# DLRM top: embedding lookups, pairwise feature dot products, three-layer MLP

A Trainium2 kernel in raw Bass, and a series of changes to it. Each change is traced through the code, then its result is given.

The batch is handled in four tiles of 128 samples, and every engine except gpsimd, which loops over the gathers tile by tile, walks the same list `plan` of lookup, transpose, gram and layer steps. Tables outside `small`, and those of `small[first_half:]` for the first half of the batch, are gathered by indirect DMA into `feat` and transposed on the tensor engine; the 1000-row tables in `small` are loaded through a three-slot ring `whole`, split into `hi` and `lo`, and looked up for half the batch at a time by one-hot matmuls. Both paths land in `featT`, a ring of `FR = 3` tile blocks, from which the grams are multiplied, copied to `z` and packed by DMA into `zT` for the MLP. The scalar and vector engines make the one-hots and copy PSUM out. Counting semaphores alone order the engines, each wait naming the count that must have been reached.

## The inputs

The reference program's inputs, by name, type and shape:

~~~text
r_bottom_output: float32 [512, 128]
ids: int32 [512, 26]
tbl_0: float32 [125000, 128]
tbl_1: float32 [12500, 128]
tbl_2: float32 [1000, 128]
tbl_3: float32 [12500, 128]
tbl_4: float32 [12500, 128]
tbl_5: float32 [1000, 128]
tbl_6: float32 [12500, 128]
tbl_7: float32 [12500, 128]
tbl_8: float32 [1250, 128]
tbl_9: float32 [1000, 128]
tbl_10: float32 [12500, 128]
tbl_11: float32 [1000, 128]
tbl_12: float32 [1250, 128]
tbl_13: float32 [1000, 128]
tbl_14: float32 [1250, 128]
tbl_15: float32 [12500, 128]
tbl_16: float32 [1250, 128]
tbl_17: float32 [12500, 128]
tbl_18: float32 [1000, 128]
tbl_19: float32 [1250, 128]
tbl_20: float32 [1000, 128]
tbl_21: float32 [1250, 128]
tbl_22: float32 [1000, 128]
tbl_23: float32 [1000, 128]
tbl_24: float32 [1250, 128]
tbl_25: float32 [1250, 128]
W_top1: float32 [479, 512]
b_top1: float32 [512]
W_top2: float32 [512, 256]
b_top2: float32 [256]
W_top3: float32 [256, 1]
~~~

## The kernel

This version passes the check below.

~~~python
from contextlib import ExitStack
import concourse.bass as bass
from concourse import mybir
FP32 = mybir.dt.float32
FP32R = mybir.dt.float32r
INT32 = mybir.dt.int32
ALU = mybir.AluOpType
ACT = mybir.ActivationFunctionType
def feature_slots(small, first_half, F):
    always = [f for f in range(1, F) if f not in small]
    return [0] + always + small[first_half:] + small[:first_half]
def triangle(F, CH):
    rows = [F - 1 - CH * m for m in range(F // CH)]
    return rows, [sum(rows[:m]) for m in range(len(rows))]
def dlrm_program(nc, bottom_t, ids, ids_t, tables, small, first_half, w1_pairs, w1_bottom, b1, W2, b2, W3, y_out):
    P = 128
    D, B = bottom_t.shape
    TABLES = len(tables)
    F = TABLES + 1
    TILES = B // P
    FS = 32
    GS = P // FS
    GROUPS = P // GS
    H1, H2 = W2.shape
    N1, N2 = H1 // P, H2 // P
    NR = 8
    Q = tables[small[0] - 1].shape[0] // NR
    assert all(tables[f - 1].shape[0] == NR * Q for f in small)
    HB = B // 2
    TH = TILES // 2
    lookups = [(0, j) for j in range(first_half)] + [(1, j) for j in range(len(small))]
    LK = len(lookups)
    half_done = [first_half - 1, LK - 1]
    def splits(q):
        return lookups[q][1] not in [j for _, j in lookups[:q]]
    def by_act(q):
        return 1 + q % 2 if splits(q) else 2
    def chunks_a(q):
        return sum(by_act(i) for i in range(q))
    def chunks_v(q):
        return NR * q - chunks_a(q)
    RA, RV = 6, 14
    RI = 5
    slots = feature_slots(small, first_half, F)
    slot_of = {f: s for s, f in enumerate(slots)}
    TU = 4
    def gathered(t):
        return slots[1:F - (first_half if t < TH else len(small))]
    def xunits(t):
        g = gathered(t)
        return [g[i:i + TU] for i in range(0, len(g), TU)]
    place = {f: k for k, f in enumerate(gathered(0))}
    GB = 4
    GU = 2 * GB
    NG = GROUPS // GU
    last = TILES - 1
    FR = 3
    CH = 3
    rows, first_row = triangle(F, CH)
    KZ = sum(rows)
    PACKS = len(rows)
    WEIGHTS = 6
    def xposes(t, u0=0, u1=F):
        return [("xpose", t, u) for u in range(u0, min(u1, len(xunits(t))))]
    def grams(t):
        return [("gram", NG * t + v) for v in range(NG)]
    def smalls(q0, q1):
        return [("small", q) for q in range(q0, q1)]
    def woven(steps, others, start=0):
        out = []
        others = list(others)
        for n, x in enumerate(steps[:-1]):
            out.append(x)
            if n >= start and others:
                out.append(others.pop(0))
        return out + others + steps[-1:]
    def named(text):
        kinds = {"s": "small", "g": "gram", "a": "layer 1", "b": "layer 2", "c": "layer 3"}
        return [("xpose", int(w[1]), int(w[2])) if w[0] == "x" else (kinds[w[0]], int(w[1:])) for w in text.split()]
    plan = named("""s0 s1 s2 x00 s3 x01 s4 x02 s5 x03 s6 x04
g0 g1 x10 g2 g3 x11 s7 s8 x12 s9 s10 x13 a0 s11 x14 b0 g4 x20 c0 s12 g5 s13 g6 x21 g7 s14 x22 x23 x24
g8 g9 x30 g10 g11 a1 x31 b1 x32 c1 x33 x34 g12 g13 g14 g15 a2 b2 c2 a3 b3 c3""")
    xsteps = [x for x in plan if x[0] in ("small", "xpose")]
    def copier(x):
        return "dve" if x[0] == "xpose" and x[1] and x[2] % 2 else "act"
    def copies_by(engine, x):
        return sum(copier(y) == engine for y in xsteps[:xsteps.index(x) + 1])
    def fills(x):
        return sum(y[0] != "small" for y in xsteps[:xsteps.index(x) + 1])
    ctx = ExitStack()
    with ctx:
        def sb(name, shape, dt=FP32):
            return ctx.enter_context(nc.sbuf_tensor(name, shape, dt))
        def pb(name, shape):
            return ctx.enter_context(nc.psum_tensor(name, shape, FP32))
        def sem(name):
            return ctx.enter_context(nc.semaphore(name))
        idx = sb("idx", [P, TILES, TABLES], INT32)
        ident = sb("ident", [P, P])
        row_int = sb("row_int", [P, NR], INT32)
        row = sb("row", [P, NR])
        minus_row = sb("minus_row", [P, NR])
        feat = sb("feat", [P, 2, len(gathered(0)), D])
        whole = sb("whole", [Q, 3, NR, D])
        hi = sb("hi", [Q, len(small), NR, D], FP32R)
        lo = sb("lo", [Q, len(small), NR, D], FP32R)
        ids_all = sb("ids_all", [Q, RI, HB], INT32)
        distance = sb("distance", [Q, HB])
        onehot_a = sb("onehot_a", [Q, RA, HB], FP32R)
        onehot_v = sb("onehot_v", [Q, RV, HB], FP32R)
        featT = sb("featT", [D, FR * P, FS])
        bottomT = sb("bottomT", [D, B])
        z = sb("z", [F, F, P])
        zT = sb("zT", [P, 2, CH, P])
        w1z = sb("w1z", [KZ, CH, H1])
        w1b = sb("w1b", [D, H1])
        w2 = sb("w2", [P, N1, H2])
        w3 = sb("w3", [P, N2])
        b1c = sb("b1c", [P, N1])
        b2c = sb("b2c", [P, N2])
        h1 = sb("h1", [P, N1, P])
        h2 = sb("h2", [P, N2, P])
        y = sb("y", [1, B])
        psX = [pb(f"psX{i}", [P, TU, P]) for i in range(2)]
        psG = [pb(f"psG{i}", [P, 2, 512]) for i in range(2)]
        psL = [pb(f"psL{i}", [P, 4, P]) for i in range(2)]
        idx_in = sem("idx_in")
        bottom_in = sem("bottom_in")
        rows_in = [[sem(f"rows_in_{t}_{u}") for u in range(len(xunits(t)))] for t in range(TILES)]
        whole_in = [sem(f"whole_in_{i}") for i in range(3)]
        ids_in = [sem(f"ids_in_{i}") for i in range(RI)]
        weights_in = sem("weights_in")
        ident_zeroed = sem("ident_zeroed")
        ident_made = sem("ident_made")
        row_numbered = sem("row_numbered")
        row_made = sem("row_made")
        pads_zeroed = sem("pads_zeroed")
        hi_made = sem("hi_made")
        lo_made = sem("lo_made")
        distance_made = sem("distance_made")
        onehot_a_made = sem("onehot_a_made")
        onehot_v_made = sem("onehot_v_made")
        onehot_a_used = sem("onehot_a_used")
        onehot_v_used = sem("onehot_v_used")
        xfilled = sem("xfilled")
        xcopied_a = sem("xcopied_a")
        xcopied_v = sem("xcopied_v")
        gram_done = sem("gram_done")
        zcopied_a = sem("zcopied_a")
        zcopied_v = sem("zcopied_v")
        packed = [sem(f"packed_{i}") for i in range(2)]
        packed_by_pool = sem("packed_by_pool")
        l1_done = sem("l1_done")
        h1_a = sem("h1_a")
        h1_v = sem("h1_v")
        l2_done = sem("l2_done")
        h2_a = sem("h2_a")
        h2_v = sem("h2_v")
        l3_done = sem("l3_done")
        y_made = sem("y_made")
        y_out_done = sem("y_out_done")
        xcopied = {"act": xcopied_a, "dve": xcopied_v}
        block = ctx.enter_context(nc.Block())
        def gram_block(n, s):
            v = psG[n % 2][FS * s:FS * s + F, :, 0:GB * GS * F]
            return v.rearrange("i k (g s j) -> i s j k g", g=GB, s=GS)[:, s]
        def z_block(n, s):
            b0 = GS * GU * (n % NG)
            v = z[:, :, b0:b0 + GS * GU].rearrange("i j (k g s) -> i s j k g", k=2, s=GS)
            return v[:, s]
        def tileT(t):
            b0 = P * ((t + 1) % FR)
            return featT[:, b0:b0 + P, :]
        def pack(eng, t, m, done):
            eng.dma_start(zT[first_row[m]:first_row[m] + rows[m], t % 2, :, :],
                          z[CH * m + 1:F, CH * m:CH * m + CH, :]).then_inc(done, 16)
        POOL_PACKS = 3
        @block.sync
        def _(sp):
            def load_ids(q):
                h, j = lookups[q]
                if q >= RI:
                    sp.wait_ge(onehot_a_made, chunks_a(q - RI + 1))
                    sp.wait_ge(onehot_v_made, chunks_v(q - RI + 1))
                sp.dma_start(ids_all[:, q % RI], ids_t[small[j] - 1:small[j], HB * h:HB * (h + 1)].to_broadcast([Q, HB])
                             ).then_inc(ids_in[q % RI], 16)
            def load_small(j):
                if j >= 3:
                    sp.wait_ge(lo_made, j - 2)
                sp.dma_start(whole[:, j % 3], tables[small[j] - 1].rearrange("(q r) d -> q r d", r=NR)
                             ).then_inc(whole_in[j % 3], 16)
            sp.dma_start(idx[:], ids.rearrange("(t p) f -> p t f", p=P)).then_inc(idx_in, 16)
            for j in range(2):
                load_ids(j)
                load_small(j)
            load_small(2)
            for q in range(2, RI):
                load_ids(q)
            sp.dma_start(bottomT[:], bottom_t).then_inc(bottom_in, 16)
            WEIGHT_LOADS = [
                (w1z[:], w1_pairs.rearrange("(c p) n -> p c n", c=CH)),
                (w1b[:], w1_bottom),
                (w2[:], W2.rearrange("(k p) n -> p k n", p=P)),
                (w3[:], W3.rearrange("(k p) o -> p (k o)", p=P)),
                (b1c[:], b1.rearrange("(k p) -> p k", p=P)),
                (b2c[:], b2.rearrange("(k p) -> p k", p=P)),
            ]
            WEIGHTS_AFTER = first_half - 3
            def pack_tile(t):
                sp.wait_ge(zcopied_a, 2 * NG * (t + 1))
                sp.wait_ge(zcopied_v, 2 * NG * (t + 1))
                if t >= 2:
                    sp.wait_ge(l1_done, N1 * (t - 1))
                for m in range(POOL_PACKS if t == last else 0, PACKS):
                    pack(sp, t, m, packed[t % 2])
            for kind, *at in plan:
                if kind == "small":
                    q = at[0]
                    if q + 3 < LK and splits(q + 3):
                        load_small(lookups[q + 3][1])
                    if q + RI < LK:
                        load_ids(q + RI)
                    if q == WEIGHTS_AFTER:
                        with nc.allow_non_contiguous_dma(reason="a bias or a weight column over partitions"):
                            for dst, src in WEIGHT_LOADS:
                                sp.dma_start(dst, src).then_inc(weights_in, 16)
                elif kind == "gram" and at[0] % NG == NG - 1:
                    pack_tile(at[0] // NG)
            sp.wait_ge(y_made, TILES)
            sp.dma_start(y_out.rearrange("b o -> o b"), y[0:1, :]).then_inc(y_out_done, 16)
            sp.wait_ge(y_out_done, 16)
        @block.gpsimd
        def _(pool):
            nc.gpsimd.memset(ident[:], 0.0).then_inc(ident_zeroed, 1)
            nc.gpsimd.iota(row_int[:], pattern=[[1, NR]], base=0, channel_multiplier=NR).then_inc(row_numbered, 1)
            pool.wait_ge(ident_zeroed, 1)
            nc.gpsimd.affine_select(out=ident[:], in_=ident[:], compare_op=ALU.not_equal, fill=1.0, base=0,
                                    pattern=[[-1, P]], channel_multiplier=1).then_inc(ident_made, 1)
            pool.wait_ge(idx_in, 16)
            for t in range(TILES):
                for u, unit in enumerate(xunits(t)):
                    if t >= 2:
                        pool.wait_ge(xfilled, fills(("xpose", t - 2, u)))
                    for f in unit:
                        nc.gpsimd.indirect_dma_start(
                            feat[:, t % 2, place[f], :], None, tables[f - 1],
                            bass.IndirectOffsetOnAxis(idx[:, t, f - 1:f], 0)).then_inc(rows_in[t][u], 16)
            pool.wait_ge(zcopied_a, 2 * NG * TILES)
            pool.wait_ge(zcopied_v, 2 * NG * TILES)
            pool.wait_ge(l1_done, N1 * (last - 1))
            for m in range(POOL_PACKS):
                pack(pool, last, m, packed_by_pool)
        @block.tensor
        def _(pe):
            def x_free(n):
                if n >= 2:
                    before = xsteps[n - 2]
                    pe.wait_ge(xcopied[copier(before)], copies_by(copier(before), before))
            def look_up(n, q):
                x_free(n)
                h, j = lookups[q]
                pe.wait_ge(hi_made, j + 1)
                pe.wait_ge(lo_made, j + 1)
                out = psX[n % 2][:, 0:TH, :].rearrange("d t b -> d (t b)")
                ca = by_act(q)
                for r in range(ca):
                    k = chunks_a(q) + r
                    pe.wait_ge(onehot_a_made, k + 1)
                    nc.tensor.matmul(out, hi[:, j, r, :], onehot_a[:, k % RA, :], start=(r == 0), stop=False)
                    nc.tensor.matmul(out, lo[:, j, r, :], onehot_a[:, k % RA, :], start=False, stop=False
                                     ).then_inc(onehot_a_used, 1)
                for r in range(ca, NR):
                    k = chunks_v(q) + r - ca
                    pe.wait_ge(onehot_v_made, k + 1)
                    nc.tensor.matmul(out, hi[:, j, r, :], onehot_v[:, k % RV, :], start=False, stop=False)
                    nc.tensor.matmul(out, lo[:, j, r, :], onehot_v[:, k % RV, :], start=False,
                                     stop=(r == NR - 1)).then_inc(onehot_v_used, 1)
            def transpose(n, t, u):
                x_free(n)
                pe.wait_ge(rows_in[t][u], 16 * len(xunits(t)[u]))
                for k, f in enumerate(xunits(t)[u]):
                    done = nc.tensor.transpose(psX[n % 2][:, k, :], feat[:, t % 2, place[f], :], ident[:])
                done.then_inc(xfilled, 1)
            def gram(n):
                t, v = n // NG, n % NG
                if v == 0:
                    newest = ("xpose", t, len(xunits(t)) - 1)
                    pe.wait_ge(xcopied_a, max(copies_by("act", newest),
                                              copies_by("act", ("small", half_done[t // TH]))))
                    if copies_by("dve", newest):
                        pe.wait_ge(xcopied_v, copies_by("dve", newest))
                if n == 0:
                    pe.wait_ge(pads_zeroed, 1)
                if n >= 2:
                    pe.wait_ge(zcopied_a, 2 * (n - 1))
                    pe.wait_ge(zcopied_v, 2 * (n - 1))
                for g in range(GU):
                    b = GS * (GU * v + g)
                    four = tileT(t)[:, b:b + GS, :]
                    done = nc.tensor.matmul(psG[n % 2][:, g // GB, (g % GB) * GS * F:(g % GB + 1) * GS * F],
                                            four.rearrange("d s f -> d (s f)"), four[:, :, 0:F],
                                            start=True, stop=True)
                done.then_inc(gram_done, 1)
            def layer_1(t):
                if t == 0:
                    pe.wait_ge(weights_in, 16 * WEIGHTS)
                if t >= 1:
                    pe.wait_ge(h2_v, t)
                    pe.wait_ge(y_made, t)
                mine = POOL_PACKS if t == last else 0
                pe.wait_ge(packed[t % 2], 16 * (PACKS * (t // 2 + 1) - mine))
                if mine:
                    pe.wait_ge(packed_by_pool, 16 * mine)
                h1_read = (h1_a, h1_v)
                for o in range(N1):
                    if o >= 2:
                        pe.wait_ge(h1_read[o % 2], 2 * t + o // 2)
                    out = psL[o % 2][:, o // 2, :]
                    for c in range(CH):
                        nc.tensor.matmul(out, w1z[:, c, P * o:P * (o + 1)], zT[0:KZ, t % 2, c, :],
                                         start=(c == 0), stop=False)
                    nc.tensor.matmul(out, w1b[:, P * o:P * (o + 1)], bottomT[:, P * t:P * (t + 1)],
                                     start=False, stop=True).then_inc(l1_done, 1)
            def layer_2(t):
                pe.wait_ge(h1_a, 2 * (t + 1))
                for o in range(N2):
                    for c in range(N1):
                        if (o, c) == (0, N1 - 1):
                            pe.wait_ge(h1_v, 2 * (t + 1))
                        elif (o, c) == (0, 1):
                            pe.wait_ge(h1_v, 2 * t + 1)
                        done = nc.tensor.matmul(psL[o][:, 2, :], w2[:, c, P * o:P * (o + 1)],
                                                h1[:, c, :], start=(c == 0), stop=(c == N1 - 1))
                    done.then_inc(l2_done, 1)
            def layer_3(t):
                for c, ready in enumerate((h2_a, h2_v)):
                    pe.wait_ge(ready, t + 1)
                    done = nc.tensor.matmul(psL[0][0:1, 3, :], w3[:, c:c + 1], h2[:, c, :],
                                            start=(c == 0), stop=(c == N2 - 1))
                done.then_inc(l3_done, 1)
            pe.wait_ge(ident_made, 1)
            for kind, *at in plan:
                if kind == "small":
                    look_up(xsteps.index((kind, *at)), *at)
                elif kind == "xpose":
                    transpose(xsteps.index((kind, *at)), *at)
                elif kind == "gram":
                    gram(*at)
                elif kind == "layer 1":
                    layer_1(*at)
                elif kind == "layer 2":
                    layer_2(*at)
                else:
                    layer_3(*at)
        def copy_rows(eng_copy, t, u):
            k, s0 = len(xunits(t)[u]), slot_of[xunits(t)[u][0]]
            n = xsteps.index(("xpose", t, u))
            return eng_copy(tileT(t)[:, :, s0:s0 + k],
                            psX[n % 2][:, 0:k, :].rearrange("d f b -> d b f"))
        @block.scalar
        def _(act):
            def split_high(j):
                act.wait_ge(whole_in[j % 3], 16 * (j // 3 + 1))
                nc.scalar.activation(hi[:, j], whole[:, j % 3], ACT.Copy).then_inc(hi_made, 1)
            def make_onehot(q):
                act.wait_ge(ids_in[q % RI], 16 * (q // RI + 1))
                for r in range(by_act(q)):
                    k = chunks_a(q) + r
                    if k:
                        act.wait_ge(onehot_a_made, k)
                    nc.scalar.activation(distance[:], ids_all[:, q % RI], ACT.Abs,
                                         bias=minus_row[0:Q, r:r + 1]).then_inc(distance_made, 1)
                    act.wait_ge(distance_made, k + 1)
                    if k >= RA:
                        act.wait_ge(onehot_a_used, k - RA + 1)
                    nc.scalar.activation(onehot_a[:, k % RA, :], distance[:], ACT.Relu, bias=1.0,
                                         scale=-1.0).then_inc(onehot_a_made, 1)
            def copy_looked_up(q):
                h, j = lookups[q]
                n = xsteps.index(("small", q))
                act.wait_ge(onehot_v_used, chunks_v(q + 1))
                t = TH * h
                if j == 0 and t + TH > FR:
                    act.wait_ge(gram_done, NG * (t + TH - FR))
                b0 = P * ((t + 1) % FR)
                nc.scalar.activation(featT[:, b0:b0 + HB, slot_of[small[j]]],
                                     psX[n % 2][:, 0:TH, :].rearrange("d t b -> d (t b)"),
                                     ACT.Copy).then_inc(xcopied_a, 1)
            def copy_transposed(t, u):
                n = xsteps.index(("xpose", t, u))
                act.wait_ge(xfilled, fills(("xpose", t, u)))
                if u == 0:
                    act.wait_ge(bottom_in, 16)
                    nc.scalar.activation(tileT(t)[:, :, slot_of[0]], bottomT[:, P * t:P * (t + 1)], ACT.Copy)
                copy_rows(lambda out, in_: nc.scalar.activation(out, in_, ACT.Copy), t, u).then_inc(xcopied_a, 1)
            def copy_gram(n):
                t = n // NG
                if t and n % NG == 0:
                    act.wait_ge(packed[(t - 1) % 2], 16 * PACKS * ((t + 1) // 2))
                act.wait_ge(gram_done, n + 1)
                for s in (0, 1):
                    nc.scalar.activation(z_block(n, s), gram_block(n, s), ACT.Copy).then_inc(zcopied_a, 1)
            def layer_1(t):
                if t == 0:
                    act.wait_ge(weights_in, 16 * WEIGHTS)
                for o in (0, 2):
                    act.wait_ge(l1_done, N1 * t + o + 1)
                    nc.scalar.activation(h1[:, o, :], psL[0][:, o // 2, :], ACT.Relu,
                                         bias=b1c[:, o:o + 1]).then_inc(h1_a, 1)
            def layer_2(t):
                act.wait_ge(l2_done, N2 * t + 1)
                nc.scalar.activation(h2[:, 0, :], psL[0][:, 2, :], ACT.Relu, bias=b2c[:, 0:1]).then_inc(h2_a, 1)
            def layer_3(t):
                act.wait_ge(l3_done, t + 1)
                nc.scalar.activation(y[0:1, P * t:P * (t + 1)], psL[0][0:1, 3, :], ACT.Copy).then_inc(y_made, 1)
            split_high(0)
            act.wait_ge(row_made, 2)
            make_onehot(0)
            split_high(1)
            make_onehot(1)
            for kind, *at in plan:
                if kind == "small":
                    q, = at
                    if q + 2 < LK and splits(q + 2):
                        split_high(lookups[q + 2][1])
                    if q + 2 < LK:
                        make_onehot(q + 2)
                    copy_looked_up(q)
                elif kind == "xpose":
                    if copier((kind, *at)) == "act":
                        copy_transposed(*at)
                elif kind == "gram":
                    copy_gram(*at)
                elif kind == "layer 1":
                    layer_1(*at)
                elif kind == "layer 2":
                    layer_2(*at)
                else:
                    layer_3(*at)
        @block.vector
        def _(dve):
            def split_low(j):
                dve.wait_ge(hi_made, j + 1)
                nc.vector.tensor_tensor(lo[:, j], whole[:, j % 3], hi[:, j], ALU.subtract).then_inc(lo_made, 1)
            def make_onehot(q, chunks):
                dve.wait_ge(ids_in[q % RI], 16 * (q // RI + 1))
                for r in chunks:
                    k = chunks_v(q) + r - by_act(q)
                    if k >= RV:
                        dve.wait_ge(onehot_v_used, k - RV + 1)
                    nc.vector.tensor_scalar(onehot_v[:, k % RV, :], ids_all[:, q % RI], row[0:Q, r:r + 1],
                                            None, ALU.is_equal).then_inc(onehot_v_made, 1)
            def prepare(q):
                if splits(q) and q:
                    split_low(lookups[q][1])
                make_onehot(q, range(by_act(q), NR))
                if q == 0:
                    split_low(0)
            def copy_transposed(t, u):
                dve.wait_ge(xfilled, fills(("xpose", t, u)))
                copy_rows(nc.vector.tensor_copy, t, u).then_inc(xcopied_v, 1)
            def copy_gram(n):
                t = n // NG
                if t and n % NG == 0:
                    dve.wait_ge(packed[(t - 1) % 2], 16 * PACKS * ((t + 1) // 2))
                dve.wait_ge(gram_done, n + 1)
                for s in (2, 3):
                    nc.vector.tensor_copy(z_block(n, s), gram_block(n, s)).then_inc(zcopied_v, 1)
            def layer_1(t):
                if t == 0:
                    dve.wait_ge(weights_in, 16 * WEIGHTS)
                for o in (1, 3):
                    dve.wait_ge(l1_done, N1 * t + o + 1)
                    nc.vector.tensor_scalar(h1[:, o, :], psL[1][:, o // 2, :], b1c[:, o:o + 1], 0.0,
                                            ALU.add, ALU.max).then_inc(h1_v, 1)
            def layer_2(t):
                dve.wait_ge(l2_done, N2 * t + 2)
                nc.vector.tensor_scalar(h2[:, 1, :], psL[1][:, 2, :], b2c[:, 1:2], 0.0,
                                        ALU.add, ALU.max).then_inc(h2_v, 1)
            dve.wait_ge(row_numbered, 1)
            nc.vector.tensor_copy(row[:], row_int[:]).then_inc(row_made, 1)
            dve.wait_ge(row_made, 1)
            nc.vector.tensor_scalar(minus_row[:], row[:], -1.0, None, ALU.mult).then_inc(row_made, 1)
            nc.vector.memset(featT[:, :, F:FS], 0.0).then_inc(pads_zeroed, 1)
            prepare(0)
            for kind, *at in plan:
                if kind == "small":
                    if at[0] + 1 < LK:
                        prepare(at[0] + 1)
                elif kind == "xpose":
                    if copier((kind, *at)) == "dve":
                        copy_transposed(*at)
                elif kind == "gram":
                    copy_gram(*at)
                elif kind == "layer 1":
                    layer_1(*at)
                elif kind == "layer 2":
                    layer_2(*at)
def kernel(**inputs):
    import numpy as _np
    import concourse.bacc as _bacc
    from concourse import mybir as _mybir
    from concourse.bass_utils import run_bass_kernel_spmd as _run
    nc = _bacc.Bacc("TRN2", target_bir_lowering=False, num_devices=1)
    F = 1 + inputs["ids"].shape[1]
    table_names = [f"tbl_{i}" for i in range(F - 1)]
    small = [f for f in range(1, F) if inputs[table_names[f - 1]].shape[0] == 1000][:8]
    first_half = 7
    W1 = _np.asarray(inputs["W_top1"])
    slots, CH = feature_slots(small, first_half, F), 3
    rows, first_row = triangle(F, CH)
    w1_pairs = _np.zeros((CH, sum(rows), W1.shape[1]), W1.dtype)
    for i in range(F):
        for j in range(i + 1, F):
            f, g = sorted((slots[i], slots[j]))
            pair = f * (F - 1) - f * (f - 1) // 2 + g - f - 1
            w1_pairs[i % CH, first_row[i // CH] + j - (CH * (i // CH) + 1)] = W1[pair]
    laid_out = {
        "bottom_t": _np.asarray(inputs["r_bottom_output"]).T,
        "ids": inputs["ids"],
        "ids_t": _np.asarray(inputs["ids"]).T,
        "w1_pairs": w1_pairs.reshape(-1, W1.shape[1]),
        "w1_bottom": W1[F * (F - 1) // 2:],
        "b1": inputs["b_top1"], "W2": inputs["W_top2"], "b2": inputs["b_top2"], "W3": inputs["W_top3"],
        **{name: inputs[name] for name in table_names},
    }
    arrays, args = {}, {}
    for name, value in laid_out.items():
        a = _np.ascontiguousarray(value)
        arrays[f"in_{name}"] = a
        args[name] = nc.dram_tensor(f"in_{name}", a.shape, _mybir.dt.from_np(a.dtype), kind="ExternalInput").ap()
    y = nc.dram_tensor("out_y", (inputs["ids"].shape[0], 1), _mybir.dt.float32, kind="ExternalOutput").ap()
    dlrm_program(nc, args["bottom_t"], args["ids"], args["ids_t"], [args[n] for n in table_names], small, first_half,
                 args["w1_pairs"], args["w1_bottom"], args["b1"], args["W2"], args["b2"], args["W3"], y)
    r = _run(nc, [arrays], core_ids=[0])
    return r.results[0]["out_y"]
~~~

## The check

Each version is built for the chip and then run in the instruction-level simulator with its race detector on. The run must end, and the outputs must be finite and agree with the reference within bounds. A version can fail by a data race (a PSUM bank conflict among them), a semaphore race, a deadlock, NaN or inf, wrong values, a read of memory that it has not written, or a refusal by the build. The simulator fills memory that was never written with NaN and refuses most reads of bytes that still belong to an earlier tile.

## Change 1, to the kernel above

~~~diff
--- before.py
+++ after.py
@@ -26,9 +26,11 @@
     NR = 8
     Q = tables[small[0] - 1].shape[0] // NR
     assert all(tables[f - 1].shape[0] == NR * Q for f in small)
+    PLAIN = 2
     HB = B // 2
     TH = TILES // 2
-    lookups = [(0, j) for j in range(first_half)] + [(1, j) for j in range(len(small))]
+    lookups = [(0, j) for j in range(first_half)]
+    lookups += [(1, j) for j in (*range(PLAIN, len(small)), *range(PLAIN))]
     LK = len(lookups)
     half_done = [first_half - 1, LK - 1]
     def splits(q):
@@ -39,8 +41,8 @@
         return sum(by_act(i) for i in range(q))
     def chunks_v(q):
         return NR * q - chunks_a(q)
-    RA, RV = 6, 14
-    RI = 5
+    RA, RV = 4, 8
+    RI = 4
     slots = feature_slots(small, first_half, F)
     slot_of = {f: s for s, f in enumerate(slots)}
     TU = 4
@@ -77,9 +79,10 @@
     def named(text):
         kinds = {"s": "small", "g": "gram", "a": "layer 1", "b": "layer 2", "c": "layer 3"}
         return [("xpose", int(w[1]), int(w[2])) if w[0] == "x" else (kinds[w[0]], int(w[1:])) for w in text.split()]
-    plan = named("""s0 s1 s2 x00 s3 x01 s4 x02 s5 x03 s6 x04
-g0 g1 x10 g2 g3 x11 s7 s8 x12 s9 s10 x13 a0 s11 x14 b0 g4 x20 c0 s12 g5 s13 g6 x21 g7 s14 x22 x23 x24
-g8 g9 x30 g10 g11 a1 x31 b1 x32 c1 x33 x34 g12 g13 g14 g15 a2 b2 c2 a3 b3 c3""")
+    plan = woven(smalls(0, first_half), xposes(0), 2)
+    plan += woven(grams(0), xposes(1, 0, 2))
+    plan += named("s7 x12 s8 x13 s9 x14 a0 g4 s10 g5 s11 x20 g6 s12 b0 g7 s13 x21 s14 x22 c0 s15 x23 x24")
+    plan += named("g8 x30 g9 x31 g10 g11 a1 x32 b1 x33 c1 x34 g12 g13 g14 g15 a2 b2 c2 a3 b3 c3")
     xsteps = [x for x in plan if x[0] in ("small", "xpose")]
     def copier(x):
         return "dve" if x[0] == "xpose" and x[1] and x[2] % 2 else "act"
@@ -191,8 +194,8 @@
                              ).then_inc(whole_in[j % 3], 16)
             sp.dma_start(idx[:], ids.rearrange("(t p) f -> p t f", p=P)).then_inc(idx_in, 16)
             for j in range(2):
+                load_small(j)
                 load_ids(j)
-                load_small(j)
             load_small(2)
             for q in range(2, RI):
                 load_ids(q)
@@ -205,7 +208,6 @@
                 (b1c[:], b1.rearrange("(k p) -> p k", p=P)),
                 (b2c[:], b2.rearrange("(k p) -> p k", p=P)),
             ]
-            WEIGHTS_AFTER = first_half - 3
             def pack_tile(t):
                 sp.wait_ge(zcopied_a, 2 * NG * (t + 1))
                 sp.wait_ge(zcopied_v, 2 * NG * (t + 1))
@@ -220,10 +222,9 @@
                         load_small(lookups[q + 3][1])
                     if q + RI < LK:
                         load_ids(q + RI)
-                    if q == WEIGHTS_AFTER:
+                    if q < WEIGHTS:
                         with nc.allow_non_contiguous_dma(reason="a bias or a weight column over partitions"):
-                            for dst, src in WEIGHT_LOADS:
-                                sp.dma_start(dst, src).then_inc(weights_in, 16)
+                            sp.dma_start(*WEIGHT_LOADS[q]).then_inc(weights_in, 16)
                 elif kind == "gram" and at[0] % NG == NG - 1:
                     pack_tile(at[0] // NG)
             sp.wait_ge(y_made, TILES)
@@ -417,14 +418,13 @@
             act.wait_ge(row_made, 2)
             make_onehot(0)
             split_high(1)
-            make_onehot(1)
             for kind, *at in plan:
                 if kind == "small":
                     q, = at
                     if q + 2 < LK and splits(q + 2):
                         split_high(lookups[q + 2][1])
-                    if q + 2 < LK:
-                        make_onehot(q + 2)
+                    if q + 1 < LK:
+                        make_onehot(q + 1)
                     copy_looked_up(q)
                 elif kind == "xpose":
                     if copier((kind, *at)) == "act":
@@ -451,11 +451,9 @@
                     nc.vector.tensor_scalar(onehot_v[:, k % RV, :], ids_all[:, q % RI], row[0:Q, r:r + 1],
                                             None, ALU.is_equal).then_inc(onehot_v_made, 1)
             def prepare(q):
-                if splits(q) and q:
+                if splits(q):
                     split_low(lookups[q][1])
                 make_onehot(q, range(by_act(q), NR))
-                if q == 0:
-                    split_low(0)
             def copy_transposed(t, u):
                 dve.wait_ge(xfilled, fills(("xpose", t, u)))
                 copy_rows(nc.vector.tensor_copy, t, u).then_inc(xcopied_v, 1)
@@ -504,7 +502,7 @@
     nc = _bacc.Bacc("TRN2", target_bir_lowering=False, num_devices=1)
     F = 1 + inputs["ids"].shape[1]
     table_names = [f"tbl_{i}" for i in range(F - 1)]
-    small = [f for f in range(1, F) if inputs[table_names[f - 1]].shape[0] == 1000][:8]
+    small = [f for f in range(1, F) if inputs[table_names[f - 1]].shape[0] == 1000]
     first_half = 7
     W1 = _np.asarray(inputs["W_top1"])
     slots, CH = feature_slots(small, first_half, F), 3
~~~

The change splits every 1000-row table, reorders the second half's lookups to begin at table 2, shrinks the one-hot and id rings, and rewrites `plan` and the weight loading. Two things are to be checked: whether the first second-half write into `featT` follows tile 0's grams although `copy_looked_up` waits on `gram_done` only at `j == 0`, and whether the rings of `RA`, `RV` and `RI` slots never deadlock.

`tileT` puts tile t in block `(t + 1) % FR`, so tiles 0 and 3 share block 1. Lookup 7, with j = 2, writes blocks 0 and 1 and has no `gram_done` wait of its own. `woven` yields g0 x10 g1 x11 g2 g3, and s7 follows. The scalar engine has then passed `act.wait_ge(gram_done, n + 1)` for n = 3. Each gram increments once, on the last of its 8 matmuls, and the Trainium skill's TensorE page has matmuls complete in program order. A count of 4 therefore means that all 32 reads of tile 0 are over.

`by_act` gives at most 2 scalar chunks per lookup, so `make_onehot(q + 1)` at step q, with `RA = 4`, reuses only slots of lookups before q. The vector engine makes at most 7 per lookup; with `RV = 8`, `prepare(q + 1)` needs uses by lookups up to q. Lookup q itself consumes only one-hots made by step q - 1. `load_ids(q + RI)` waits for those same one-hots, and its ids are needed at step q + 3. No wait points forward in `plan`.

Verdict: it passes the check.

Result: the version passed the check.

## Change 2, on top of change 1

~~~diff
--- before.py
+++ after.py
@@ -26,11 +26,9 @@
     NR = 8
     Q = tables[small[0] - 1].shape[0] // NR
     assert all(tables[f - 1].shape[0] == NR * Q for f in small)
-    PLAIN = 2
     HB = B // 2
     TH = TILES // 2
-    lookups = [(0, j) for j in range(first_half)]
-    lookups += [(1, j) for j in (*range(PLAIN, len(small)), *range(PLAIN))]
+    lookups = [(0, j) for j in range(first_half)] + [(1, j) for j in range(len(small))]
     LK = len(lookups)
     half_done = [first_half - 1, LK - 1]
     def splits(q):
@@ -81,7 +79,7 @@
         return [("xpose", int(w[1]), int(w[2])) if w[0] == "x" else (kinds[w[0]], int(w[1:])) for w in text.split()]
     plan = woven(smalls(0, first_half), xposes(0), 2)
     plan += woven(grams(0), xposes(1, 0, 2))
-    plan += named("s7 x12 s8 x13 s9 x14 a0 g4 s10 g5 s11 x20 g6 s12 b0 g7 s13 x21 s14 x22 c0 s15 x23 x24")
+    plan += named("s6 x12 s7 x13 s8 a0 s9 b0 x14 c0 g4 s10 g5 s11 x20 g6 s12 g7 s13 x21 x22 s14 x23 x24")
     plan += named("g8 x30 g9 x31 g10 g11 a1 x32 b1 x33 c1 x34 g12 g13 g14 g15 a2 b2 c2 a3 b3 c3")
     xsteps = [x for x in plan if x[0] in ("small", "xpose")]
     def copier(x):
@@ -208,6 +206,7 @@
                 (b1c[:], b1.rearrange("(k p) -> p k", p=P)),
                 (b2c[:], b2.rearrange("(k p) -> p k", p=P)),
             ]
+            WEIGHTS_AFTER = first_half - 3
             def pack_tile(t):
                 sp.wait_ge(zcopied_a, 2 * NG * (t + 1))
                 sp.wait_ge(zcopied_v, 2 * NG * (t + 1))
@@ -222,9 +221,10 @@
                         load_small(lookups[q + 3][1])
                     if q + RI < LK:
                         load_ids(q + RI)
-                    if q < WEIGHTS:
+                    if q == WEIGHTS_AFTER:
                         with nc.allow_non_contiguous_dma(reason="a bias or a weight column over partitions"):
-                            sp.dma_start(*WEIGHT_LOADS[q]).then_inc(weights_in, 16)
+                            for dst, src in WEIGHT_LOADS:
+                                sp.dma_start(dst, src).then_inc(weights_in, 16)
                 elif kind == "gram" and at[0] % NG == NG - 1:
                     pack_tile(at[0] // NG)
             sp.wait_ge(y_made, TILES)
@@ -503,7 +503,7 @@
     F = 1 + inputs["ids"].shape[1]
     table_names = [f"tbl_{i}" for i in range(F - 1)]
     small = [f for f in range(1, F) if inputs[table_names[f - 1]].shape[0] == 1000]
-    first_half = 7
+    first_half = 6
     W1 = _np.asarray(inputs["W_top1"])
     slots, CH = feature_slots(small, first_half, F), 3
     rows, first_row = triangle(F, CH)
~~~

The change moves one lookup out of the first half by setting `first_half` to 6, restores ascending table order in the second half, and issues all weight loads at one step. Two things are to be checked: whether every `featT` slot a gram reads is filled by its gather or lookup first, and whether `load_small` refills each `whole` slot after `lo_made` releases it and before `split_high` needs it.

Five units per tile fit only 27 features: 20 gathered for tiles 0 and 1, 17 for tiles 2 and 3. Slots 1 to 20 and 21 to 26 are then covered by gathers and six lookups in the first half, slots 1 to 17 and 18 to 26 by gathers and nine lookups in the second; slot 0 comes from `bottomT` at u = 0. `gram` waits at v = 0 on the copies through the last unit and through `half_done`, which is lookup 5 or 14. These are 11 scalar copies for g0, 18 scalar and 2 vector for g4, 26 and 4 for g8, 29 and 6 for g12, and each of those steps stands earlier in `plan`.

Tables 3, 4 and 5 load at s0, s1 and s2 after `lo_made` 1, 2 and 3, produced by `prepare(0)` to `prepare(2)`. Tables 6, 7 and 8 load at s9, s10 and s11; they need `lo_made` 4, 5 and 6, and six splits were finished by `prepare(5)` at s4. For these three, `split_high` runs one lookup step after the load and waits for 48, the sum of that slot's three loads.

Verdict: it passes the check.

Result: the version passed the check.

## Change 3, on top of change 1

~~~diff
--- before.py
+++ after.py
@@ -26,11 +26,9 @@
     NR = 8
     Q = tables[small[0] - 1].shape[0] // NR
     assert all(tables[f - 1].shape[0] == NR * Q for f in small)
-    PLAIN = 2
     HB = B // 2
     TH = TILES // 2
-    lookups = [(0, j) for j in range(first_half)]
-    lookups += [(1, j) for j in (*range(PLAIN, len(small)), *range(PLAIN))]
+    lookups = [(0, j) for j in range(first_half)] + [(1, j) for j in range(len(small))]
     LK = len(lookups)
     half_done = [first_half - 1, LK - 1]
     def splits(q):
~~~

The change puts the second half's lookups back in ascending table order, so tables 7 and 8 are first used by the last two lookups. Two things are to be checked: whether `load_small`, `split_high` and `split_low` for those tables run early enough in the unchanged `plan` that no engine deadlocks, and whether the `gram_done` wait at `j == 0` precedes every second-half write to tile 0's part of `featT`.

Lookups 14 and 15 are now the first with j = 7 and j = 8. The sync engine calls `load_small(7)` at s11 and `load_small(8)` at s12, needing `lo_made` 5 and 6 when seven low parts exist since `prepare(6)` at s5. Both precede g7, where `pack_tile(1)` makes that engine wait for copies. `split_high(7)` and `split_high(8)` run at s12 and s13 and wait for 48 on `whole_in[1]` and `whole_in[2]`, three loads each. `split_low` follows at s13 and s14 after `hi_made` 8 and 9, and the matmuls of s14 and s15 take the results. Each wait is fed by an earlier step, so no circle closes.

Lookup 7 has j = 0 and t = 2, so `t + TH > FR` is 4 > 3 and the scalar engine waits for `gram_done` to reach 4, one increment per gram of tile 0. Lookups 8 to 15 are copied later on that engine. Tile 3's transposes also write block 1: the scalar ones come later still, and x31 and x33 run on the vector engine after its own `dve.wait_ge(gram_done, n + 1)` for g3.

Verdict: it passes the check.

Result: the version passed the check.

## Change 4, to the kernel above

~~~diff
--- before.py
+++ after.py
@@ -26,9 +26,11 @@
     NR = 8
     Q = tables[small[0] - 1].shape[0] // NR
     assert all(tables[f - 1].shape[0] == NR * Q for f in small)
+    PLAIN = 2
     HB = B // 2
     TH = TILES // 2
-    lookups = [(0, j) for j in range(first_half)] + [(1, j) for j in range(len(small))]
+    lookups = [(0, j) for j in range(first_half)]
+    lookups += [(1, j) for j in (*range(PLAIN, len(small)), *range(PLAIN))]
     LK = len(lookups)
     half_done = [first_half - 1, LK - 1]
     def splits(q):
~~~

The change reorders the second half's lookups so that they start at table 2 and end with tables 0 and 1. Two things are to be checked: whether table 7, now first used at lookup 12, still passes through `whole`, `hi` and `lo` in the order the semaphore counts assume, and whether lookup 7 writes `featT` only after tile 0's grams, with the `gram_done` wait tied to `j == 0`.

Table 7 sits in `whole` slot 7 % 3 = 1, last held by table 4. At s9, `splits(12)` holds and `load_small(7)` waits for `lo_made` 5, which covers tables 0 to 4; `prepare(6)` at s5 has already brought the count to 7. At s10 `split_high(7)` waits for 48 on `whole_in[1]`, the loads of tables 1, 4 and 7, and raises `hi_made` to 8. At s11 `prepare(12)` waits for that 8 and raises `lo_made` to 8, which lookup 12 needs. Tables are still split in the order 0 to 7, so the waits of `j + 1` by lookups 7 to 11 ask for 3 to 7, and those of lookups 13 and 14 for 1 and 2, all reached.

Lookup 7 has j = 2 and skips the wait in `copy_looked_up`. It writes blocks 0 and 1, and block 1 was tile 0's. The plan reads `g2 g3 x11 s7`, and `copy_gram(3)` on the scalar engine waits for `gram_done` 4. That same engine issues the lookup's copy afterwards, so tile 0's four grams have finished reading.

Verdict: it passes the check.

Result: the version passed the check.

## Change 5, on top of change 2

~~~diff
--- before.py
+++ after.py
@@ -26,9 +26,11 @@
     NR = 8
     Q = tables[small[0] - 1].shape[0] // NR
     assert all(tables[f - 1].shape[0] == NR * Q for f in small)
+    PLAIN = 2
     HB = B // 2
     TH = TILES // 2
-    lookups = [(0, j) for j in range(first_half)] + [(1, j) for j in range(len(small))]
+    lookups = [(0, j) for j in range(first_half)]
+    lookups += [(1, j) for j in (*range(PLAIN, len(small)), *range(PLAIN))]
     LK = len(lookups)
     half_done = [first_half - 1, LK - 1]
     def splits(q):
~~~

The change reorders the second half's lookups to run from table 2 upward and finish with tables 0 and 1, keeping `first_half` at 6. Two things are to be checked: whether the `featT` block shared by tiles 0 and 3 is free when lookup 6 is copied without the `j == 0` wait, and whether `hi_made` and `lo_made` counts match tables 6 to 8, now split at lookups 10 to 12.

Tile 0 lies in block (0 + 1) % 3 = 1 and tile 3 in block (3 + 1) % 3 = 1. Lookup 6 is j = 2 of the second half, so it writes blocks 0 and 1 without the wait that now falls to lookup 13. The steps before s6 are g0 x10 g1 x11 g2 g3, and the scalar engine runs `copy_gram(3)` among them, which waits for `gram_done` 4. The increment sits on each gram's last matmul, so all reads of tile 0 are finished when that engine comes to copy lookup 6.

`load_small` for tables 6, 7 and 8 falls at s7, s8 and s9 and waits for `lo_made` 4, 5 and 6; `prepare(5)` at s4 made it 6. `split_high` at s8, s9 and s10 waits for 48 on each `whole_in`, three loads per slot, and takes `hi_made` to 7, 8 and 9. `split_low` at s9, s10 and s11 waits for those values and takes `lo_made` to the same. Lookups 10, 11 and 12 wait for 7, 8 and 9 on both, and lookups 13 and 14 for 1 and 2, so each count names the right table.

Verdict: it passes the check.

Result: the version passed the check.
